# A change to a kernel

A Trainium2 kernel in Tile for eight cores. Each change is traced through the code before it is run; then its result is given, and at the end why.

## The inputs

From the reference program:

~~~python
kernel_name = 'mk_seq_postln_d1_jaxref_r8_4d3ddc'
~~~

The reference program's inputs, by name, type and shape, before any split over the cores:

~~~text
L0_attn_x: bfloat16 [16, 512, 128]
L0_attn_Wq: bfloat16 [128, 128]
L0_attn_Wk: bfloat16 [128, 128]
L0_attn_Wv: bfloat16 [128, 128]
L0_attn_Wo: bfloat16 [128, 128]
L0_attn_bo: bfloat16 [128]
L0_ffn_gamma: bfloat16 [128]
L0_ffn_beta: bfloat16 [128]
L0_ffn_Wg: bfloat16 [8, 128]
L0_ffn_W1: bfloat16 [8, 128, 512]
L0_ffn_b1: bfloat16 [8, 512]
L0_ffn_W2: bfloat16 [8, 512, 128]
L0_ffn_b2: bfloat16 [8, 128]
~~~

## The kernel

This version passes the check below.

~~~python
from contextlib import ExitStack
import ml_dtypes
import numpy as np
import concourse.bass as bass
import concourse.tile as tile
from concourse import mybir
from concourse.libnrt import (
    PhysicalAddress,
    get_dma_mask_from_physical,
    logical_to_physical_core_id,
)
BF = mybir.dt.bfloat16
F32 = mybir.dt.float32
ALU = mybir.AluOpType
ACT = mybir.ActivationFunctionType
AX = mybir.AxisListType
ET = mybir.EngineType
_N_CORES = 8
EPS = 1e-5
NB, S, D = 2, 512, 128
H, HD = 16, 8
E, F = 8, 512
def input_shard_spec():
    return {"L0_attn_x": (("core_a", "core_b", "hbm"), None, None)}
def _const_tables():
    p = np.arange(128)
    ident = np.eye(128, dtype=np.float32)
    maskv = (p[:, None] // 32 == np.arange(32)[None, :] // 8).astype(np.float32)
    tri = (np.arange(32)[None, :] >= p[:, None] % 32).astype(np.float32)
    maskk = np.repeat(((p[:, None] % 32) // 8 == np.arange(4)[None, :]), 32, axis=1).astype(np.float32)
    return np.concatenate([ident, maskk, maskv, tri], axis=1).astype(ml_dtypes.bfloat16)
UNITS = [[0]] + [[i, 16 - i] for i in range(1, 8)] + [[8]]
STEPS = [(kbs, pr) for kbs in UNITS for pr in range(2)]
SCALE = float(1.0 / np.sqrt(8.0))
def kernel(tc: tile.TileContext, ins: dict, outs: list) -> None:
    nc = tc.nc
    cbf_d = nc.inline_tensor(_const_tables(), name="cbf")
    with ExitStack() as ctx:
        _body(tc, nc, ctx, ins, outs[0], cbf_d)
def _body(tc, nc, ctx, ins, out, cbf_d):
    x = ins["L0_attn_x"]
    V, P, A, T = nc.vector, nc.gpsimd, nc.scalar, nc.tensor
    const = ctx.enter_context(tc.sbuf_pool(name="const", bufs=1))
    work = ctx.enter_context(tc.sbuf_pool(name="work", bufs=2))
    ptp = ctx.enter_context(tc.sbuf_pool(name="ptp", bufs=9))
    hp = ctx.enter_context(tc.sbuf_pool(name="hp", bufs=5))
    drp = ctx.enter_context(tc.tile_pool(name="drp", bufs=2, space=bass.MemoryType.DRAM))
    ps_m = ctx.enter_context(tc.psum_pool(name="ps_m", bufs=2))
    actx = ctx.enter_context(ExitStack())
    ps_sc = actx.enter_context(tc.psum_pool(name="ps_sc", bufs=2, reuse_waits="tile"))
    ps_nd = actx.enter_context(tc.psum_pool(name="ps_nd", bufs=1, reuse_waits="tile"))
    ctx.enter_context(tc.manual_schedule())
    x_sb = [const.tile([128, 4, D], BF, name=f"x_sb{b}") for b in range(NB)]
    cbf = const.tile([128, 320], BF, name="cbf_sb")
    wq = const.tile([128, 128], BF, name="wq")
    wk = const.tile([128, 128], BF, name="wk")
    wv = const.tile([128, 128], BF, name="wv")
    wo = const.tile([128, 128], BF, name="wo")
    nc.sync.dma_start(out=x_sb[0][:], in_=x[0].rearrange("(p t) d -> p t d", t=4))
    A.dma_start(out=cbf[:], in_=cbf_d[:])
    nc.sync.dma_start(out=wk[:], in_=ins["L0_attn_Wk"][:])
    A.dma_start(out=wq[:], in_=ins["L0_attn_Wq"][:])
    nc.sync.dma_start(out=wv[:], in_=ins["L0_attn_Wv"][:])
    nc.sync.dma_start(out=x_sb[1][:], in_=x[1].rearrange("(p t) d -> p t d", t=4))
    nc.sync.dma_start(out=wo[:], in_=ins["L0_attn_Wo"][:])
    ident = cbf[:, 0:128]
    maskk = cbf[:, 128:256].rearrange("p (j c) -> p j c", j=4)
    maskv = cbf[:, 256:288]
    tri = cbf[:, 288:320]
    dummy = const.tile([128, 512], BF, name="dummy")
    V.memset(dummy[:], 0.0)
    warm = const.tile([128, 1], F32, name="warm")
    V.memset(warm[:], 0.0)
    A.activation(warm[:], warm[:], ACT.Tanh)
    A.activation(warm[:], warm[:], ACT.Exp)
    nhalf = const.tile([128, 8], F32, name="nhalf")
    P.memset(nhalf[:], -0.5)
    bo_bc = const.tile([128, D], BF, name="bo_bc")
    P.dma_start(out=bo_bc[:], in_=ins["L0_attn_bo"][:].partition_broadcast(128))
    gam = const.tile([128, 1], BF, name="gam")
    bet = const.tile([128, 1], BF, name="bet")
    P.dma_start(out=gam[:], in_=ins["L0_ffn_gamma"][:].rearrange("(d o) -> d o", o=1))
    P.dma_start(out=bet[:], in_=ins["L0_ffn_beta"][:].rearrange("(d o) -> d o", o=1))
    wg = const.tile([8, 128], BF, name="wg")
    P.dma_start(out=wg[:], in_=ins["L0_ffn_Wg"][:])
    b1sb = const.tile([32, 128], BF, name="b1sb")
    P.dma_start(out=b1sb[:], in_=ins["L0_ffn_b1"].rearrange("e (c p) -> (e c) p", p=128))
    b2sb = const.tile([8, 128], BF, name="b2sb")
    P.dma_start(out=b2sb[:], in_=ins["L0_ffn_b2"][:])
    w1 = const.tile([128, E, F], BF, name="w1")
    w2 = const.tile([128, E, 4, D], BF, name="w2")
    for e in range(0, E, 2):
        nc.sync.dma_start(out=w1[:, e:e + 2, :], in_=ins["L0_ffn_W1"][e:e + 2].rearrange("e d f -> d e f"))
        nc.sync.dma_start(out=w2[:, e:e + 2], in_=ins["L0_ffn_W2"][e:e + 2].rearrange("e (c p) d -> p e c d", p=128))
    xb = [const.tile([128, 4, D], F32, name=f"xb{b}") for b in range(NB)]
    qt = [const.tile([128, S], BF, name=f"qt{b}") for b in range(NB)]
    xt = [const.tile([128, S], BF, name=f"xt{b}") for b in range(NB)]
    kbd = [const.tile([128, 16, 4, 32], BF, name=f"kbd{b}") for b in range(NB)]
    vbd = [const.tile([128, 16, 4, 32], BF, name=f"vbd{b}") for b in range(NB)]
    wgt = const.tile([128, 8], BF, name="wgt")
    b1t = const.tile([128, 32], F32, name="b1t")
    gt = [const.tile([128, 4, 8], F32, name=f"gt{b}") for b in range(NB)]
    x2 = [const.tile([128, 4, D], F32, name=f"x2{b}") for b in range(NB)]
    xnt = [const.tile([128, S], BF, name=f"xnt{b}") for b in range(NB)]
    acc = [const.tile([128, 4, D], F32, name=f"acc{b}") for b in range(NB)]
    attnT = [const.tile([128, 16, 32], BF, name=f"attnT{b}") for b in range(NB)]
    mine = [const.tile([128, 4, D], BF, name=f"mine{b}") for b in range(NB)]
    recv = [const.tile([128, _N_CORES, 4, D], BF, name=f"recv{b}") for b in range(NB)]
    def prep_small():
        t = ps_m.tile([128, 512], BF, name="misc")
        T.transpose(t[:, 0:8], wg[:], ident[0:8, 0:8])
        T.transpose(t[:, 8:40], b1sb[:], ident[0:32, 0:32])
        V.tensor_copy(out=wgt[:], in_=t[:, 0:8])
        V.tensor_copy(out=b1t[:], in_=t[:, 8:40])
    def prep_xt(b):
        t = ps_m.tile([128, 4, 128], BF, name="misc")
        for i in range(4):
            T.transpose(t[:, i], x_sb[b][:, i, :], ident)
        V.tensor_copy(out=xt[b][:].rearrange("d (p t) -> d t p", t=4), in_=t[:])
    kt = [const.tile([128, 16, 32], BF, name=f"kt{b}") for b in range(NB)]
    def evac(eng, o, i):
        if eng is A:
            A.copy(out=o, in_=i)
        else:
            eng.tensor_copy(out=o, in_=i)
    def prep_k(b, eng):
        t = ps_m.tile([128, 512], F32, name="misc")
        T.matmul(t[:], wk[:], xt[b][:], start=True, stop=True)
        evac(eng, kt[b][:].rearrange("p k c -> p (k c)"), t[:])
    def prep_kbd(b, k4, eng):
        eng.tensor_tensor(out=kbd[b][:, k4 * 4:k4 * 4 + 4], in0=kt[b][:, k4 * 4:k4 * 4 + 4].unsqueeze(2).to_broadcast([128, 4, 4, 32]),
                          in1=maskk.unsqueeze(1).to_broadcast([128, 4, 4, 32]), op=ALU.mult)
    def prep_q(b, eng):
        t = ps_m.tile([128, 512], F32, name="misc")
        T.matmul(t[:], wq[:], xt[b][:], start=True, stop=True)
        evac(eng, qt[b][:], t[:])
    def prep_v(b, k4):
        t = ps_m.tile([128, 512], F32, name="misc")
        for i in range(4):
            kb = k4 * 4 + i
            for j in range(4):
                T.matmul(t[32 * j:32 * j + 32, i * 128:(i + 1) * 128], xt[b][:, kb * 32:kb * 32 + 32], wv[:],
                         start=True, stop=True, skip_group_check=True)
        V.tensor_tensor(out=vbd[b][:, k4 * 4:k4 * 4 + 4].rearrange("p k g c -> p (k g) c"),
                        in0=t[:].rearrange("p (a c) -> p a c", c=32),
                        in1=maskv.unsqueeze(1).to_broadcast([128, 16, 32]), op=ALU.mult)
    sct, ptt, ndt = {}, {}, {}
    def wid(kbs):
        return sum(512 - 32 * kb for kb in kbs)
    def att_s(b, n):
        kbs, pr = STEPS[n]
        sc = ps_sc.tile([128, 2, 512], F32, name="sc")
        c0 = 0
        for kb in kbs:
            w = 512 - 32 * kb
            for gi in range(2):
                g = pr * 2 + gi
                T.matmul(sc[:, gi, c0:c0 + w], kbd[b][32 * g:32 * g + 32, kb].rearrange("p j c -> p (j c)"),
                         qt[b][32 * g:32 * g + 32, 32 * kb:512], start=True, stop=True)
            c0 += w
        pt = ptp.tile([128, 2, 512], BF, name="pt")
        A.activation(pt[:, :, 0:c0], sc[:, :, 0:c0], ACT.Exp, scale=SCALE)
        ptt[b, n] = pt
    def att_tri(b, n):
        kbs, pr = STEPS[n]
        pt = ptt[b, n]
        c0 = 0
        for kb in kbs:
            V.tensor_tensor(out=pt[:, :, c0:c0 + 32], in0=pt[:, :, c0:c0 + 32],
                            in1=tri.unsqueeze(1).to_broadcast([128, 2, 32]), op=ALU.mult)
            c0 += 512 - 32 * kb
    def att_pv(b, u):
        kbs = UNITS[u]
        pts = [ptt.pop((b, 2 * u + pr)) for pr in range(2)]
        if b not in ndt:
            ndt[b] = [ps_nd.tile([128, S], F32, name=f"nd{i}") for i in range(2)]
        if u and not (b == 0 and 3 <= u <= 6):
            for g in range(4):
                T.matmul(ndt[b][0][32 * g:32 * g + 32, 0:320], dummy[:, 0:32], dummy[:, 0:320], start=False, stop=False,
                         skip_group_check=True)
        c0 = 0
        for kb in kbs:
            w = 512 - 32 * kb
            for half in range(2):
                for g in range(4):
                    dn = half ^ (g // 2)
                    lhs = maskv if dn else vbd[b][:, kb, g, :]
                    T.matmul(ndt[b][dn][32 * g:32 * g + 32, 32 * kb:512], lhs, pts[g // 2][:, g % 2, c0:c0 + w],
                             start=kb == 0, stop=kb == 8, skip_group_check=True)
            c0 += w
    rect, att_t, scr = {}, {}, {}
    def att_norm(b):
        num, den = ndt[b]
        dt_ = work.tile([128, 16, 4, 8], F32, name="dent")
        rc = work.tile([128, 16, 4], F32, name="rc")
        rec = work.tile([128, S], F32, name="rec")
        at = work.tile([128, 16, 32], BF, name="at")
        scr[b] = drp.tile([128, S], BF, name="scr")
        V.transpose(dt_[:].rearrange("p k j d -> p (k j d)"), den[:])
        V.reciprocal(rc[:], dt_[:, :, :, 0])
        V.transpose(rec[:].rearrange("p (k j d) -> p k j d", j=4, d=8), rc[:].unsqueeze(3).to_broadcast([128, 16, 4, 8]))
        yield
        V.tensor_tensor(out=at[:].rearrange("p i q -> p q i"), in0=num[:].rearrange("p (q i) -> p q i", i=16),
                        in1=rec[:].rearrange("p (q i) -> p q i", i=16), op=ALU.mult)
        nc.sync.dma_start(out=scr[b][:], in_=at[:].rearrange("p i q -> p (i q)"))
        src = scr[b][:].rearrange("(h d) (q c) -> d q h c", d=8, c=32)
        for i in range(8):
            eng = P if i % 3 == 2 else nc.sync
            eng.dma_start(out=attnT[b][i::8], in_=src[i])
        yield
    xdone, accd = set(), set()
    phase = ["att"]
    def w(us):
        n = us / 0.93 if phase[0] == "att" else us * 1.5 / 0.571
        for _ in range(max(1, round(n))):
            yield
    def ffn_pre(b):
        pj = ps_m.tile([128, 4, D], F32, name="misc")
        av = attnT[b][:].rearrange("p h c -> p (h c)")
        for t in range(4):
            T.matmul(pj[:, t], av[:, t::4], wo[:], start=True, stop=True)
        z = work.tile([128, 4, D], F32, name="z")
        V.tensor_tensor(out=z[:], in0=pj[:], in1=xb[b][:], op=ALU.add)
        st = work.tile([128, 4, 6], F32, name="st")
        mv = work.tile([128, 4, 2], F32, name="mv")
        for i in range(4):
            V.bn_stats(st[:, i], z[:, i])
        for i in range(4):
            V.bn_aggr(mv[:, i], st[:, i])
        vv = work.tile([128, 2, 4], F32, name="vv")
        V.tensor_scalar(vv[:, 0], mv[:, :, 1], EPS, None, op0=ALU.add)
        V.tensor_scalar(vv[:, 1], mv[:, :, 1], 1.0 + EPS, EPS * EPS, op0=ALU.mult, op1=ALU.add)
        rr = work.tile([128, 2, 4], F32, name="rr")
        for k in (1, 0):
            P.tensor_tensor(out=rr[:, k], in0=vv[:, k], in1=nhalf[:, 0:4], op=ALU.pow)
        r1x2 = work.tile([128, 4], F32, name="r1x2")
        P.tensor_scalar(r1x2[:], rr[:, 0], 2.0, None, op0=ALU.mult)
        for i in range(4):
            P.tensor_scalar(x2[b][:, i], z[:, i], mv[:, i, 0:1], r1x2[:, i:i + 1], op0=ALU.subtract, op1=ALU.mult)
        yield from w(3.0)
        xh = work.tile([128, 4, D], BF, name="xh")
        for i in range(4):
            V.tensor_scalar(xh[:, i], z[:, i], mv[:, i, 0:1], rr[:, 1, i:i + 1], op0=ALU.subtract, op1=ALU.mult)
        yield from w(1.2)
        t = ps_m.tile([128, 512], BF, name="misc")
        for i in range(4):
            T.transpose(t[:, i * 128:(i + 1) * 128], xh[:, i, :], ident)
        V.tensor_scalar(xnt[b][:], t[:], gam[:], bet[:], op0=ALU.mult, op1=ALU.add)
        xdone.add(b)
        yield from w(1.2)
        lg = ps_m.tile([128, 4, 8], F32, name="misc")
        for i in range(4):
            T.matmul(lg[:, i], xnt[b][:, i * 128:(i + 1) * 128], wgt[:], start=True, stop=True)
        lgs = work.tile([128, 4, 8], F32, name="lgs")
        V.tensor_copy(out=lgs[:], in_=lg[:])
        m8 = work.tile([128, 4, 8], F32, name="m8")
        for i in range(4):
            V.max(m8[:, i], lgs[:, i])
        ex = work.tile([128, 4, 8], F32, name="ex")
        V.tensor_tensor(out=ex[:], in0=lgs[:], in1=m8[:, :, 0:1].to_broadcast([128, 4, 8]), op=ALU.subtract)
        msk = work.tile([128, 4, 8], F32, name="msk")
        V.tensor_tensor(out=msk[:], in0=lgs[:], in1=m8[:, :, 1:2].to_broadcast([128, 4, 8]), op=ALU.is_ge)
        yield from w(1.5)
        A.activation(ex[:], ex[:], ACT.Tanh, scale=0.5)
        yield from w(0.5)
        V.tensor_scalar(ex[:], ex[:], -1.0, 1.0, op0=ALU.mult, op1=ALU.add)
        V.reciprocal(ex[:], ex[:])
        V.tensor_scalar(ex[:], ex[:], 2.0, -1.0, op0=ALU.mult, op1=ALU.add)
        zs = work.tile([128, 4], F32, name="zs")
        V.tensor_reduce(zs[:], ex[:], axis=AX.X, op=ALU.add)
        V.tensor_tensor(out=ex[:], in0=ex[:], in1=msk[:], op=ALU.mult)
        ts = work.tile([128, 4], F32, name="ts")
        V.tensor_reduce(ts[:], ex[:], axis=AX.X, op=ALU.add)
        V.scalar_tensor_tensor(ts[:], zs[:], 1e-9, ts[:], op0=ALU.mult, op1=ALU.add)
        V.reciprocal(ts[:], ts[:])
        V.tensor_tensor(out=gt[b][:], in0=ex[:], in1=ts[:].unsqueeze(2).to_broadcast([128, 4, 8]), op=ALU.mult)
        gtb = work.tile([128, 4, 8], BF, name="gtb")
        V.tensor_copy(out=gtb[:], in_=gt[b][:])
        yield from w(2.6)
        t = ps_m.tile([128, 512], BF, name="misc")
        for i in range(4):
            T.transpose(t[0:8, i * 128:(i + 1) * 128], gtb[:, i, :], ident)
        gtt = work.tile([8, S], BF, name="gtt")
        V.tensor_copy(out=gtt[:], in_=t[0:8, :])
        yield from w(0.8)
        t = ps_m.tile([128, 4, D], F32, name="misc")
        for i in range(4):
            T.matmul(t[:, i], gtt[:, i * 128:(i + 1) * 128], b2sb[:], start=True, stop=True)
        V.tensor_tensor(out=acc[b][:], in0=t[:], in1=x2[b][:], op=ALU.add)
        accd.add(b)
        yield
    htt = {}
    def moe_up(b, e, c):
        if c == 0:
            htt[b, e] = hp.tile([128, 4, S], BF, name="ht")
        ht = htt[b, e]
        hps = mpool[0].tile([128, 512], F32, name="hps")
        T.matmul(hps[:], w1[:, e, c * 128:(c + 1) * 128], xnt[b][:], start=True, stop=True)
        A.activation(ht[:, c], hps[:], ACT.Gelu_apprx_tanh, bias=b1t[:, e * 4 + c:e * 4 + c + 1])
    yt = {}
    def moe_down(b, e, i, late=False):
        ht = htt[b, e]
        if i == 0:
            yt[0] = mpool[1].tile([128, 4, D], F32, name="y")
        y = yt[0]
        for c in range(4):
            T.matmul(y[:, i], ht[:, c, i * 128:(i + 1) * 128], w2[:, e, c], start=c == 0, stop=c == 3)
        if late:
            combine(b, e, y, (i,))
        elif i == 3:
            pend.append((b, e, y, range(4)))
    pend = []
    def combine(b, e, y, ks):
        for k in ks:
            V.scalar_tensor_tensor(acc[b][:, k], y[:, k], gt[b][:, k, e:e + 1], acc[b][:, k], op0=ALU.mult, op1=ALU.add)
    def flush():
        while pend and pend[0][0] in accd:
            combine(*pend.pop(0))
    def warmup(n, cols):
        for _ in range(n):
            T.matmul(wps[0][:, 0:cols], dummy[:, 0:128], dummy[:, 0:cols], start=True, stop=True, skip_group_check=True)
    def final_ln(b, lo=0, hi=4):
        n = hi - lo
        st = work.tile([128, 4, 6], F32, name="stf")
        mv = work.tile([128, 4, 2], F32, name="mvf")
        for i in range(lo, hi):
            V.bn_stats(st[:, i], acc[b][:, i])
        yield
        for i in range(lo, hi):
            V.bn_aggr(mv[:, i], st[:, i])
        v3 = work.tile([128, 4], F32, name="v3")
        V.tensor_scalar(v3[:, 0:n], mv[:, lo:hi, 1], EPS, None, op0=ALU.add)
        r3 = work.tile([128, 4], F32, name="r3")
        P.tensor_tensor(out=r3[:, 0:n], in0=v3[:, 0:n], in1=nhalf[:, 0:n], op=ALU.pow)
        yield
        yield
        yield
        for i in range(lo, hi):
            V.tensor_scalar(mine[b][:, i], acc[b][:, i], mv[:, i, 0:1], r3[:, i - lo:i - lo + 1], op0=ALU.subtract, op1=ALU.mult)
        yield
    def send(cc, b):
        recv_sem = cc.sems[b]
        for arm in tc.SwitchCoreId(engines=[ET.Pool, ET.SP], n=128):
            rank = arm.logical % 8
            root = logical_to_physical_core_id(arm.logical - rank, arm.node_id_4)
            ra = PhysicalAddress.from_phys(root, node_id=arm.node_id_4)
            if rank != 0:
                mask = get_dma_mask_from_physical(arm.pa.phys, root)
                cc.remote_dma(recv[b][:, rank], mine[b][:], remote_sem=recv_sem, pid=ra.pnc,
                              routing_id=ra.rid, dma_engine_mask=mask)
            else:
                if b == 0:
                    cc.wait_entry_barrier(synchronizes=[recv[0][:], recv[1][:]])
                o = out.rearrange("(r b) (p t) d -> b p r (t d)", b=NB, t=4)[b]
                nc.sync.dma_start(out=o[:, 0], in_=mine[b][:].rearrange("p t d -> p (t d)"))
                total = 0
                for r in range(1, 8):
                    src = logical_to_physical_core_id(arm.logical + r, arm.node_id_4)
                    total += bin(get_dma_mask_from_physical(src, root)).count("1")
                cc.wait_inc(recv_sem, total, acquire=[recv[b][:]])
                nc.sync.dma_start(out=o[:, 1:8], in_=recv[b][:, 1:8].rearrange("p r t d -> p r (t d)"))
    mpool = []
    order = [0, 3, 1, 2]
    def prep1():
        prep_small()
        yield
        prep_xt(1)
        yield
        prep_k(1, V)
        yield
        prep_q(1, V)
        for k4 in order:
            prep_kbd(1, k4, P)
        yield
        for k4 in order:
            yield from until(lambda: cur[0][1] % 2 == 1)
            prep_v(1, k4)
            yield
    def until(f):
        while not f():
            yield
    cur = [None]
    ndt[0] = [ps_nd.tile([128, S], F32, name=f"nd{i}") for i in range(2)]
    wps = [ndt[0][0]]
    warmup(6, 512)
    prep_xt(0)
    warmup(1, 512)
    tk = ps_m.tile([128, 16, 32], F32, name="misc")
    tkf = tk[:].rearrange("p k c -> p (k c)")
    T.matmul(tkf, wk[:], xt[0][:], start=True, stop=True)
    V.tensor_tensor(out=kbd[0][:, 0:4], in0=tk[:, 0:4].unsqueeze(2).to_broadcast([128, 4, 4, 32]),
                    in1=maskk.unsqueeze(1).to_broadcast([128, 4, 4, 32]), op=ALU.mult)
    prep_q(0, A)
    A.copy(out=kt[0][:].rearrange("p k c -> p (k c)"), in_=tkf)
    warmup(2, 512)
    for k4 in order[1:]:
        prep_kbd(0, k4, P)
    for b in range(NB):
        P.tensor_tensor(out=xb[b][:], in0=x_sb[b][:], in1=bo_bc[:].unsqueeze(1).to_broadcast([128, 4, D]), op=ALU.add)
    jobs = []
    def tick():
        for q in list(jobs):
            while q:
                try:
                    next(q[0])
                    break
                except StopIteration:
                    q.pop(0)
            if not q:
                jobs.remove(q)
    def idle(n):
        for _ in range(n):
            yield
    seq = [(b, n) for b in range(NB) for n in range(18)]
    vat = {0: 0, 3: 3, 5: 1, 7: 2}
    for idx, (b, n) in enumerate(seq):
        att_s(b, n)
        if b == 0 and n in vat:
            prep_v(0, vat[n])
        cur[0] = (b, n)
        if b == 0 and n in (1, 2):
            warmup(2, 512)
        if (b, n) == (0, 6):
            jobs.append([prep1()])
        tick()
        if idx:
            att_tri(*seq[idx - 1])
        if n % 2 == 1 and idx > 1:
            pb, pn = seq[idx - 2]
            if (b, n) not in ((1, 3), (1, 5)):
                att_pv(pb, pn // 2)
        if (b, n) == (1, 1):
            jobs.append([att_norm(0), idle(8), ffn_pre(0)])
        if b == 1 and n in (5, 6):
            att_pv(1, n - 5)
    att_tri(*seq[-1])
    att_pv(1, 8)
    for _ in att_norm(1):
        pass
    while 0 not in xdone:
        tick()
    actx.close()
    mpool.append(ctx.enter_context(tc.psum_pool(name="ps_h", bufs=4, reuse_waits="tile")))
    mpool.append(ctx.enter_context(tc.psum_pool(name="ps_y", bufs=2, reuse_waits="tile")))
    ups = [(b, e, c) for b in range(NB) for e in range(E) for c in range(4)]
    phase[0] = "moe"
    for _ in range(13):
        moe_up(*ups.pop(0))
        tick()
    jobs.append([idle(4), ffn_pre(1)])
    def moe(k):
        b, e, i = k // 32, (k // 4) % 8, k % 4
        while ups and 64 - len(ups) - k < max(6, 13 - k // 5):
            moe_up(*ups.pop(0))
        if i == 0:
            while len(pend) > 1:
                flush()
                if len(pend) > 1:
                    tick()
        moe_down(b, e, i, late=k >= 60)
        flush()
        if k == 34:
            jobs.append([final_ln(0)])
        tick()
        flush()
    for k in range(56):
        moe(k)
    with tc.collective(replica_groups=[list(range(8))], shared_outs=[recv[0][:], recv[1][:]], sems=2) as cc:
        send(cc, 0)
        for k in range(56, 64):
            moe(k)
        for _ in final_ln(1):
            pass
        send(cc, 1)
~~~

## The check

Each version is built for the chip and then run in the instruction-level simulator with its race detector on. The run must end, and the outputs must be finite and agree with the reference within bounds. A version can fail by a data race, a semaphore race, a deadlock, NaN or inf, wrong values, a read of memory that it has not written, or a refusal by the build. The simulator fills memory that was never written with NaN and refuses most reads of bytes that still belong to an earlier tile. Tile gives a tile its slot at its first write; tiles of one tag take their slots in the order in which the code first writes them, while other ready work may be reordered; a deadlock over slots is found when the kernel is built.

## Change 1, to the kernel above

~~~diff
--- before.py
+++ after.py
@@ -28,16 +28,22 @@
     maskv = (p[:, None] // 32 == np.arange(32)[None, :] // 8).astype(np.float32)
     tri = (np.arange(32)[None, :] >= p[:, None] % 32).astype(np.float32)
     maskk = np.repeat(((p[:, None] % 32) // 8 == np.arange(4)[None, :]), 32, axis=1).astype(np.float32)
-    return np.concatenate([ident, maskk, maskv, tri], axis=1).astype(ml_dtypes.bfloat16)
+    hsel = (p[:, None] // 8 == np.arange(16)[None, :]).astype(np.float32)
+    q = p[:, None, None] + 128 * np.arange(4)[None, :, None]
+    causal = np.where(np.arange(512)[None, None, :] <= q, 0.0, -1e30).astype(np.float32).reshape(128, 2048)
+    return np.concatenate([ident, maskk, maskv, tri, hsel], axis=1).astype(ml_dtypes.bfloat16), causal.astype(ml_dtypes.bfloat16)
 UNITS = [[0]] + [[i, 16 - i] for i in range(1, 8)] + [[8]]
 STEPS = [(kbs, pr) for kbs in UNITS for pr in range(2)]
 SCALE = float(1.0 / np.sqrt(8.0))
+SAFE = 75.0
 def kernel(tc: tile.TileContext, ins: dict, outs: list) -> None:
     nc = tc.nc
-    cbf_d = nc.inline_tensor(_const_tables(), name="cbf")
+    cbf_np, causal_np = _const_tables()
+    cbf_d = nc.inline_tensor(cbf_np, name="cbf")
+    causal_d = nc.inline_tensor(causal_np, name="causal")
     with ExitStack() as ctx:
-        _body(tc, nc, ctx, ins, outs[0], cbf_d)
-def _body(tc, nc, ctx, ins, out, cbf_d):
+        _body(tc, nc, ctx, ins, outs[0], cbf_d, causal_d)
+def _body(tc, nc, ctx, ins, out, cbf_d, causal_d):
     x = ins["L0_attn_x"]
     V, P, A, T = nc.vector, nc.gpsimd, nc.scalar, nc.tensor
     const = ctx.enter_context(tc.sbuf_pool(name="const", bufs=1))
@@ -51,7 +57,7 @@
     ps_nd = actx.enter_context(tc.psum_pool(name="ps_nd", bufs=1, reuse_waits="tile"))
     ctx.enter_context(tc.manual_schedule())
     x_sb = [const.tile([128, 4, D], BF, name=f"x_sb{b}") for b in range(NB)]
-    cbf = const.tile([128, 320], BF, name="cbf_sb")
+    cbf = const.tile([128, 336], BF, name="cbf_sb")
     wq = const.tile([128, 128], BF, name="wq")
     wk = const.tile([128, 128], BF, name="wk")
     wv = const.tile([128, 128], BF, name="wv")
@@ -67,12 +73,15 @@
     maskk = cbf[:, 128:256].rearrange("p (j c) -> p j c", j=4)
     maskv = cbf[:, 256:288]
     tri = cbf[:, 288:320]
+    hsel = cbf[:, 320:336]
     dummy = const.tile([128, 512], BF, name="dummy")
     V.memset(dummy[:], 0.0)
     warm = const.tile([128, 1], F32, name="warm")
     V.memset(warm[:], 0.0)
     A.activation(warm[:], warm[:], ACT.Tanh)
     A.activation(warm[:], warm[:], ACT.Exp)
+    hones = const.tile([16, 1], BF, name="hones")
+    V.memset(hones[:], 1.0)
     nhalf = const.tile([128, 8], F32, name="nhalf")
     P.memset(nhalf[:], -0.5)
     bo_bc = const.tile([128, D], BF, name="bo_bc")
@@ -210,6 +219,7 @@
         yield
     xdone, accd = set(), set()
     phase = ["att"]
+    guarded = []
     def w(us):
         n = us / 0.93 if phase[0] == "att" else us * 1.5 / 0.571
         for _ in range(max(1, round(n))):
@@ -247,6 +257,8 @@
             T.transpose(t[:, i * 128:(i + 1) * 128], xh[:, i, :], ident)
         V.tensor_scalar(xnt[b][:], t[:], gam[:], bet[:], op0=ALU.mult, op1=ALU.add)
         xdone.add(b)
+        while not guarded:
+            yield
         yield from w(1.2)
         lg = ps_m.tile([128, 4, 8], F32, name="misc")
         for i in range(4):
@@ -376,6 +388,70 @@
             yield from until(lambda: cur[0][1] % 2 == 1)
             prep_v(1, k4)
             yield
+    nrm = const.tile([16, NB, 2], F32, name="nrm")
+    def guard_norms(b):
+        for k, src in enumerate((qt[b][:], kt[b][:].rearrange("p k c -> p (k c)"))):
+            sq = work.tile([128, S], BF, name="sq")
+            P.tensor_tensor(out=sq[:], in0=src, in1=src, op=ALU.mult)
+            yield from w(2.5)
+            t = ps_m.tile([128, 512], F32, name="misc")
+            T.matmul(t[0:16, :], hsel, sq[:], start=True, stop=True)
+            V.tensor_reduce(nrm[:, b, k:k + 1], t[0:16, :], axis=AX.X, op=ALU.max)
+            yield
+    flag = const.tile([1, 1], mybir.dt.int32, name="flag")
+    def guard_flag():
+        safe = work.tile([16, NB], F32, name="safe")
+        safeb = work.tile([16, NB], BF, name="safeb")
+        V.tensor_tensor(out=safe[:], in0=nrm[:, :, 0], in1=nrm[:, :, 1], op=ALU.mult)
+        V.tensor_scalar(safeb[:], safe[:], float((SAFE / SCALE) ** 2), None, op0=ALU.is_le)
+        yield from w(1.0)
+        t = ps_m.tile([128, 512], F32, name="misc")
+        for b in range(NB):
+            T.matmul(t[0:1, 0:1], safeb[:, b:b + 1], hones[:], start=b == 0, stop=b == 1)
+        V.tensor_scalar(flag[:], t[0:1, 0:1], float(16 * NB) - 0.5, None, op0=ALU.is_lt)
+        yield
+    def exact_attention(b):
+        cm = xpool[0].tile([128, 4, S], BF, name="cm")
+        nc.sync.dma_start(out=cm[:].rearrange("p a k -> p (a k)"), in_=causal_d[:])
+        raw = drp.tile([H, S, HD], BF, name="raw")
+        vt = xpool[0].tile([128, 4, 128], BF, name="vt")
+        for kt_ in range(4):
+            t = ps_m.tile([128, 512], F32, name="misc")
+            T.matmul(t[:, 0:128], xt[b][:, kt_ * 128:(kt_ + 1) * 128], wv[:], start=True, stop=True)
+            V.tensor_copy(out=vt[:, kt_], in_=t[:, 0:128])
+        for qb in range(4):
+            ot = xpool[0].tile([128, H, HD], BF, name="ot")
+            for h in range(H):
+                g, j = h // 4, h % 4
+                sp = ps_sc.tile([128, 2, 512], F32, name="sc")
+                T.matmul(sp[:, 0].rearrange("p (k c) -> p k c", c=32), qt[b][32 * g:32 * g + 32, qb * 128:(qb + 1) * 128],
+                         kbd[b][32 * g:32 * g + 32, :, j, :], start=True, stop=True)
+                sm = xpool[0].tile([128, S], F32, name="sm")
+                V.scalar_tensor_tensor(sm[:], sp[:, 0], SCALE, cm[:, qb], op0=ALU.mult, op1=ALU.add)
+                nm = xpool[0].tile([128, 2], F32, name="nm")
+                V.tensor_reduce(nm[:, 0:1], sm[:], axis=AX.X, op=ALU.max)
+                V.tensor_scalar(nm[:, 0:1], nm[:, 0:1], -1.0, None, op0=ALU.mult)
+                pe = xpool[0].tile([128, S], BF, name="pe")
+                A.activation(pe[:], sm[:], ACT.Exp, bias=nm[:, 0:1])
+                V.tensor_reduce(nm[:, 1:2], pe[:], axis=AX.X, op=ALU.add)
+                V.reciprocal(nm[:, 1:2], nm[:, 1:2])
+                tp = ps_m.tile([128, 512], BF, name="misc")
+                for c in range(4):
+                    T.transpose(tp[:, c * 128:(c + 1) * 128], pe[:, c * 128:(c + 1) * 128], ident)
+                pts = xpool[0].tile([128, S], BF, name="pts")
+                V.tensor_copy(out=pts[:], in_=tp[:])
+                op = ps_m.tile([128, 512], F32, name="misc")
+                for c in range(4):
+                    T.matmul(op[:, 0:8], pts[:, c * 128:(c + 1) * 128], vt[:, c, h * 8:h * 8 + 8], start=c == 0, stop=c == 3)
+                V.tensor_scalar(ot[:, h], op[:, 0:8], nm[:, 1:2], None, op0=ALU.mult)
+            nc.sync.dma_start(out=raw[:, qb * 128:(qb + 1) * 128, :].rearrange("h q d -> q h d"), in_=ot[:])
+        rt = xpool[0].tile([128, 4, 128], BF, name="rt")
+        nc.sync.dma_start(out=rt[:], in_=raw[:].rearrange("h q d -> (h q d)").rearrange("(t p c) -> p t c", p=128, c=128))
+        tp = ps_m.tile([128, 512], BF, name="misc")
+        for t in range(4):
+            T.transpose(tp[:, t * 128:(t + 1) * 128], rt[:, t, :], ident)
+        V.tensor_copy(out=attnT[b][:].rearrange("p h c -> p (h c)"), in_=tp[:])
+    xpool = [ctx.enter_context(tc.sbuf_pool(name="xpool", bufs=1))]
     def until(f):
         while not f():
             yield
@@ -431,6 +507,8 @@
                 att_pv(pb, pn // 2)
         if (b, n) == (1, 1):
             jobs.append([att_norm(0), idle(8), ffn_pre(0)])
+        if (b, n) == (1, 6):
+            jobs.append([guard_norms(0), guard_norms(1), guard_flag()])
         if b == 1 and n in (5, 6):
             att_pv(1, n - 5)
     att_tri(*seq[-1])
@@ -439,6 +517,15 @@
         pass
     while 0 not in xdone:
         tick()
+    rflag = nc.values_load(flag[0:1, 0:1], min_val=0, max_val=1)
+    with tc.If(rflag > 0):
+        for b in range(NB):
+            exact_attention(b)
+        xdone.discard(0)
+        redo = ffn_pre(0)
+        while 0 not in xdone:
+            next(redo)
+    guarded.append(True)
     actx.close()
     mpool.append(ctx.enter_context(tc.psum_pool(name="ps_h", bufs=4, reuse_waits="tile")))
     mpool.append(ctx.enter_context(tc.psum_pool(name="ps_y", bufs=2, reuse_waits="tile")))
~~~

### Trace

**Step 1. The hunks in order.**
- `_const_tables` adds `hsel` (16 columns, so `cbf` goes from 320 to 336) and returns a second table, `causal`, [128, 2048] bf16 in DRAM.
- `hones` [16, 1] is new, memset on Vector.
- `guarded` is new, and `ffn_pre` now spins on `while not guarded: yield` after `xdone.add(b)`.
- `guard_norms`, `guard_flag` and `exact_attention` are new. They use `nrm`, `flag`, tags `sq`, `safe`, `safeb`, PSUM tags `misc` and `sc`, and a pool `xpool` with `bufs=1`.
- At `(1, 6)` a job queue `[guard_norms(0), guard_norms(1), guard_flag()]` is appended.
- After the loop `while 0 not in xdone`, `nc.values_load(flag[0:1, 0:1], ...)` and a `tc.If` block are added, then `guarded.append(True)`.

**Step 2. Constants.** Widths are 128+128+32+32+16 = 336, which equals the new `cbf` tile, and `hsel = cbf[:, 320:336]` lies inside it. `A.dma_start(out=cbf[:], in_=cbf_d[:])` fills all of it. `hones` is written by `V.memset(hones[:], 1.0)`. `causal` has 4·512 = 2048 columns, the size of `cm` flattened. These close.

**Step 3. Operands of the guard.** `sq` is computed on Pool from `qt` and `kt`, both SBUF, so Pool touches no PSUM. `T.matmul(t[0:16, :], hsel, sq[:])` has K=128, M=16, N=512 in fp32: one bank, the limit the Trainium skill gives on its PSUM page. `nrm[:, b, k:k+1]` is written by Vector from PSUM, 16 partitions. In `guard_flag` the matmul has K=16, with both operands bf16 at partition 0. Both `b` matmuls write element `t[0:1, 0:1]` with `start` on the first only, so the sum is kept. `flag` is an int32 in SBUF. No operand is illegal.

**Step 4. Are qt and kt of both batches ready at (1, 6)?** Batch 0 is written before the loop (`prep_q(0, A)`, `A.copy(out=kt[0]...)`). Batch 1 comes from `prep1`, started at `(0, 6)`: its first four items take the ticks at `(0, 6)` through `(0, 9)`, well before batch 1 is scored. Those reads follow their writes.

**Step 5. Who writes `flag`, and when?** The only writer is `V.tensor_scalar(flag[:], t[0:1, 0:1], ...)` in `guard_flag`, and it is emitted only when the Python generator is advanced. The question is whether enough ticks are taken before `values_load`.

Yields per guard generator, with `phase[0] == "att"`, where `w(us)` yields `max(1, round(us / 0.93))`:
- `w(2.5)`: round(2.688) = 3.
- One `k` of `guard_norms`: 3 + 1 = 4 yields. Two `k`: 8. Both batches: 16.
- `guard_flag`: `w(1.0)` = round(1.075) = 1 yield, then the write of `flag` on the next advance.

`tick` takes one yield per queue per call; when a generator ends it is popped and the next is advanced within the same call. So ticks 1 to 8 after the append serve `guard_norms(0)`, ticks 9 to 16 serve `guard_norms(1)`, tick 17 emits `safe` and `safeb`, and tick 18 emits the write of `flag`.

**Step 6. Ticks available.** In iteration `(1, 6)` `tick()` precedes `jobs.append`, so the append at `(1, 6)` is first advanced at `(1, 7)`. The last iteration is `(1, 17)`. That gives n = 7 to 17: 11 ticks. `for _ in att_norm(1): pass` calls no `tick`. The remaining chance is `while 0 not in xdone: tick()`.

**Step 7. When does xdone receive 0?** The queue `[att_norm(0), idle(8), ffn_pre(0)]` is appended at `(1, 1)` after that tick, so its first advance is at n=2.
- `att_norm(0)`: two yields, n = 2, 3.
- `idle(8)`: n = 4 to 11.
- `ffn_pre(0)` to `w(3.0)`: round(3.226) = 3 yields, n = 12, 13, 14.
- `xh`, then `w(1.2)`: round(1.29) = 1 yield, n = 15.
- n = 16: the transposes, `xnt`, `xdone.add(b)`, and then the spin on `guarded`.

So 0 is in `xdone` at `(1, 16)`. The `while` after the loop runs zero times. The guard queue has had exactly 11 ticks: eight for batch 0, and three of the four for batch 1's `k=0`. At this point `nrm[:, 1, :]` is unwritten, `safe` is not computed, and `guard_flag` has not even begun.

**Step 8. What follows.** `rflag = nc.values_load(flag[0:1, 0:1], min_val=0, max_val=1)` is emitted next, with no earlier write to `flag` anywhere in the code. `flag` comes from `const` and no memset touches it. Tile derives dependencies from accesses already traced, so it can make this load wait for no writer; the later write in the MoE phase becomes a write after a read. Tile gives a tile its slot at its first write, and this tile has had none. The load therefore reads bytes nobody has written. Every schedule has this order, because it is fixed when the code is traced.

**Step 9. Could reordering rescue the read?** The producing instruction is emitted after the `If`, in a later tick, and a read traced before a write is not moved behind it. No rescue comes from there.

**Step 10. The remaining places.** `exact_attention` is traced inside the `If`. It reads `causal_d`, and `vt`, `raw` and `rt` are written before they are read. Its attnT layout: `rt` row h·32 + s//16 and column (s%16)·8 + d give, after the transposes, partition (s%16)·8 + d and free h·32 + s//16, the layout `attnT[b][i::8]` had. `xpool` adds about 10.5 KiB per partition, against large room. PSUM stays at 2 + 4 + 2 banks. `redo` stops at the same `yield` after `xdone.add(0)`, and the queued `ffn_pre(0)` uses only `xnt` and `x2` afterwards. Nothing here is met before the flag load.

**Step 11. Weighing.** The one certain fault is the load of `flag` 7 ticks before its writer is emitted. Whether the builder or the simulator reports it is not in the printed lines, but in substance it is a read of memory never written. A wrong branch would come only after that read. The forecast is a failure on the unwritten read.

Verdict before the run: it reads memory that it has not written, or goes out of bounds (chance of passing: 4 in 100).

### Result

The version read memory that it had not written, or went out of bounds.

~~~text
concourse.bass_interp.WorkerFailure: Worker process crashed during simulation: 1 (exit code 1), 2 (exit code 1), 3 (exit code 1), 4 (exit code 1), 5 (exit code 1), 6 (exit code 1), 7 (exit code 1), 8 (exit code 1)
Worker 1 raised RuntimeError: Attempt to read data for sbuf tensor flag_194 (id: 54) accessed memory that's uninitialized
(The other workers' errors are in this exception's `raised`, and on stderr.)
~~~

## Trying a fix

Steps 5 to 8 found this fault: the uninitialized tensor `flag_194` is `flag`, loaded after 11 of the 18 ticks its writer needs. The repair must supply the missing ticks before `values_load`, without waiting for `ffn_pre(0)`, which spins on `guarded`.

~~~diff
--- before.py
+++ after.py
@@ -516,5 +516,5 @@
     for _ in att_norm(1):
         pass
-    while 0 not in xdone:
+    while 0 not in xdone or len(jobs) > 1:
         tick()
     rflag = nc.values_load(flag[0:1, 0:1], min_val=0, max_val=1)
~~~

By then `prep1` has ended, so `jobs` holds the spinning `ffn_pre(0)` queue and the guard queue. Seven more ticks emit both norms and `flag`; an eighth removes the guard queue and ends the loop. No pool grows, and each guard `misc` tile is written and read in one step. The remaining risk is the `tc.If` block and its join, which the first fault may have hidden, so a pass is likely but not sure. Chance of passing: 77 in 100.

The patched version passed the check.

The run confirms that the extra ticks are enough for the load of `flag` and that the check met no second fault behind it. It was not run on a chip, and it does not show that the branch of `exact_attention` gives right values. The patch cures the fault. It gives up interleaving eight guard ticks with attention or MoE work; appending the guard queue at `(0, 17)`, after that tick, would also supply 18 ticks, but that was not run.

## Why change 1 failed

The rule is in the code: job code is emitted only when `tick()` advances its generator, and Tile can order a load only after writes already traced. In the failing version nothing forces the guard queue to finish before `values_load`, because the loop before it watches only `xdone`. Before the change no register was loaded from a job's result, so that loop was enough.

A chip would branch on whatever those bytes held, so the guard would decide nothing.

The trace in hindsight. Steps 5 to 8 decided it, and their counts hold for phase "att".

Step 11 is false in "7 ticks before its writer is emitted". After the `If`, `phase[0]` becomes "moe", so batch 1's second `w(2.5)` yields 7 and `w(1.0)` yields 3. In the failing version the write falls on the 13th further tick, the 24th after the append. The patched version takes its further ticks while the phase is still "att", so there seven are right. Step 10's "about 10.5 KiB" is about 10.3 KiB.

Step 9 rested on builder behaviour not printed. The result bears it out, and settles step 11's doubt about who reports the read: the simulator does. The passing run showed no second fault.

To carry over. When a value loaded for a branch is produced by a generator that ticks advance, check that the loop before the load waits for that producer, or else count the ticks between its append and the load against its yields.
